# A change to a kernel

A Trainium2 kernel in Tile. Each change is traced through the code before it is run; then its result is given, and at the end why.

## The inputs

From the reference program:

~~~python
kernel_name = 'mk_decoder_postln_d1_seqx_r4_81aeb2'
~~~

The reference program's inputs, by name, type and shape:

~~~text
x: float32 [8, 112, 256]
ctx_1024: float32 [8, 375, 256]
mask_1x1xSxS2_ik0: int32 [1, 1, 112, 375]
L0_attn_w_qkv: float32 [256, 3072]
L0_attn_w_out: float32 [1024, 256]
L0_attn_b_out: float32 [256]
L0_xattn_Wq: float32 [256, 256]
L0_xattn_bq: float32 [256]
L0_xattn_Wk: float32 [256, 256]
L0_xattn_bk: float32 [256]
L0_xattn_Wv: float32 [256, 256]
L0_xattn_bv: float32 [256]
L0_xattn_Wo: float32 [256, 256]
L0_xattn_bo: float32 [256]
L0_ffn_up: float32 [8, 512, 256]
L0_ffn_gate: float32 [8, 512, 256]
L0_ffn_down: float32 [8, 256, 512]
L0_ffn_router: float32 [8, 256]
L0_ffn_w_up_s: float32 [512, 256]
L0_ffn_w_gate_s: float32 [512, 256]
L0_ffn_w_down_s: float32 [256, 512]
~~~

## The kernel

This version passes the check below.

~~~python
from contextlib import ExitStack
import concourse.bass as bass
import concourse.tile as tile
from concourse import mybir
from concourse.masks import make_identity
from concourse._compat import with_exitstack
F32 = mybir.dt.float32
I32 = mybir.dt.int32
AF = mybir.ActivationFunctionType
ALU = mybir.AluOpType
AX = mybir.AxisListType
P = 128
EPS = 1e-5
NEG = -1e30
BIG = 3.0e38
STEP = """
S0 c0 E0 F1 s0 c1 T00- T01- e0 S1 w0 F2 T02- E1 c2 s1 V0- T10- t00- e1 F3 T12- T11- c3 F4 c4 t01- w1
V1- F5 S2 k0 u0- t10- E2 t11+ S3 v0+ v1+ E3 T20+ T21+ o T22- T30+ F6 u1- k1+ T32- k3- V2- n q1 T31+
k2 q2 V3+
"""
FIRST = """
k5+ s0 e0 k7+ k6 w0 k4 u2+ s1 t00+ e1 u3+ t01+ k0 w1 c0 u1- v0+ c1 t10+ t11+ k2 v1+ o k1+ n c2 c3 z
q1 u0- q2 k3+ c4
"""
LAST = """
S0 E0 F1 a0- b0- F2 T00+ S1 E1 T01- T02+ F3 a1+ F4 T10- V0+ T12- T11- S2 V1- b1- F5 E2 b3- a2- r
T20- R T22- S3 E3 b2- T21+ a3- T30+ T31+ F6 T32+ V2+ V3+
"""
@with_exitstack
def decoder_layer(
    ctx: ExitStack,
    tc: tile.TileContext,
    x, xT, ctxT, mask,
    w_qkv, w_out, b_out,
    WqT, bq, WkT, bk, WvT, bv, WoT, bo,
    upT, gateT, downT, routerT, upsT, gatesT, downsT,
    out,
):
    nc = tc.nc
    B, S, D = x.shape
    NT = B * S
    S2 = ctxT.shape[1] // B
    KD = D // P
    INNER = w_out.shape[0]
    DH = 64
    NC = INNER // P
    XH, XD = 16, 16
    JT = 125
    NJ = S2 // JT
    E, _, H = upT.shape
    KH = H // P
    NTT = NT // P
    HB = B // 2
    HT = HB * S
    NG = 4
    NOV = (NT - 1) // P
    NS = E + NOV
    NOBODY = 1 << 20
    const = ctx.enter_context(tc.tile_pool(name="const", bufs=1))
    small = ctx.enter_context(tc.tile_pool(name="small", bufs=6))
    ps_sc = ctx.enter_context(tc.tile_pool(name="ps_sc", bufs=2, space=bass.MemoryType.PSUM))
    ps_t = ctx.enter_context(tc.tile_pool(name="ps_t", bufs=2, space=bass.MemoryType.PSUM))
    ps_m = ctx.enter_context(tc.tile_pool(name="ps_m", bufs=2, space=bass.MemoryType.PSUM))
    V, A, G = nc.vector, nc.scalar, nc.gpsimd
    def sc_tile():
        return ps_sc.tile([P, 2, 512], F32, tag="sc", name="sc")
    def t_tile():
        return ps_t.tile([P, 512], F32, tag="pt", name="pt")
    def m_tile():
        return ps_m.tile([P, 512], F32, tag="mm", name="mm")
    order = ExitStack()
    order.enter_context(tc.manual_schedule())
    xs_stack = ctx.enter_context(ExitStack())
    xc = xs_stack.enter_context(tc.tile_pool(name="xc", bufs=1, side="right"))
    xp = xs_stack.enter_context(tc.tile_pool(name="xp", bufs=2, side="right"))
    sa = ExitStack()
    ac = sa.enter_context(tc.tile_pool(name="ac", bufs=1))
    ap_ = sa.enter_context(tc.tile_pool(name="ap", bufs=2))
    xT_sb = ac.tile([P, KD, NT], F32, name="xT_sb")
    wqkv = [ac.tile([P, KD, INNER], F32, name=f"w{n}") for n in "qkv"]
    wo1 = ac.tile([P, NC, D], F32, name="wo1")
    bo1 = ac.tile([S, D], F32, name="bo1")
    xrec = const.tile([S, B, D + 1], F32, name="xrec")
    xres = xrec[:, :, 0:D]
    r = const.tile([S, B, D], F32, name="r")
    mv = const.tile([S, B, 2], F32, name="mv")
    x2T = const.tile([P, KD, NT], F32, name="x2T")
    lgs = const.tile([S, B, E], F32, name="lgs")
    rt = const.tile([P, KD, E], F32, name="rt")
    load = nc.sync.dma_start
    xT_v = xT.rearrange("(k p) n -> p k n", p=P)
    w_v = w_qkv.rearrange("(k p) n -> p k n", p=P)
    def load_w(start, n, c, width):
        start(out=wqkv[n][:, :, bass.ds(c, width)], in_=w_v[:, :, bass.ds(n * INNER + c, width)])
    load(out=xT_sb[:, :, 0 : 2 * S], in_=xT_v[:, :, 0 : 2 * S])
    load_w(A.dma_start, 0, 0, 256)
    load_w(load, 1, 0, 256)
    load_w(A.dma_start, 0, 256, 256)
    load_w(load, 1, 256, 256)
    for n in range(3):
        load_w(load, n, 512 if n < 2 else 0, 512)
    load_w(load, 2, 512, 512)
    wx = {n: xc.tile([P, KD, D], F32, name=f"wx{n}") for n in "qkvo"}
    bq_sb = xc.tile([P, KD], F32, name="bq_sb")
    bk_sb = xc.tile([P, KD], F32, name="bk_sb")
    bv_sb = xc.tile([JT, D], F32, name="bv_sb")
    bo2 = xc.tile([S, D], F32, name="bo2")
    mask_sb = xc.tile([S, S2], I32, name="mask_sb")
    ctx_v = ctxT.rearrange("(k p) n -> p k n", p=P)
    cTs = {}
    def load_context(b):
        cTs[b] = xp.tile([P, KD, S2], F32, tag="cT", name="cT")
        load(out=cTs[b], in_=ctx_v[:, :, bass.ts(b, S2)])
    load_context(0)
    for n, w in (("k", WkT), ("v", WvT)):
        load(out=wx[n], in_=w.rearrange("(k p) n -> p k n", p=P))
    load(out=bk_sb, in_=bk)
    load(out=bv_sb, in_=bv.partition_broadcast(JT))
    load(out=xT_sb[:, :, 2 * S :], in_=xT_v[:, :, 2 * S :])
    load(out=xres, in_=x.rearrange("b s d -> s b d"))
    load(out=bo1, in_=b_out.partition_broadcast(S))
    load(out=wo1, in_=w_out.rearrange("(c p) n -> p c n", p=P))
    load(out=wx["q"], in_=WqT.rearrange("(k p) n -> p k n", p=P))
    load(out=bq_sb, in_=bq)
    load(out=mask_sb, in_=mask[0, 0])
    load(out=bo2, in_=bo.partition_broadcast(S))
    wo_v = WoT.rearrange("(c i q d) n -> c q i d n", c=KD, i=4, q=2)
    for c in range(KD):
        for q in range(2):
            load(out=wx["o"][q * 64 : q * 64 + 64, c, :], in_=wo_v[c, q])
    load(out=rt, in_=routerT.rearrange("(k p) e -> p k e", p=P))
    ident = const.tile([P, P], F32, name="ident")
    make_identity(nc, ident)
    mhalf = const.tile([P, 1], F32, name="mhalf")
    G.memset(mhalf, -0.5)
    G.iota(
        xrec[:, :, D : D + 1].bitcast(I32), pattern=[[S, B], [0, 1]], base=0, channel_multiplier=1
    )
    par_i = const.tile([P, 1], I32, name="par_i")
    G.iota(par_i, pattern=[[0, 1]], base=0, channel_multiplier=1)
    V.tensor_scalar(par_i, par_i, 16, None, ALU.bitwise_and)
    hsel = const.tile([P, 2], F32, name="hsel")
    V.tensor_scalar(hsel[:, 1:2], par_i, 0.25 / 16, None, ALU.mult)
    V.tensor_scalar(hsel[:, 0:1], hsel[:, 1:2], -1.0, 0.25, ALU.mult, ALU.add)
    vcs = [xc.tile([JT, NJ, XH, 32], F32, name=f"vc{i}") for i in range(2)]
    for v in vcs:
        G.memset(v[:, :, :, XD:], 0.0)
        G.memset(v[:, :, :, XD : XD + 1], 1.0)
    oneh_ = const.tile([S, B + 1, E], F32, name="oneh")
    upto = const.tile([S, B + 1, E], F32, name="upto")
    G.memset(upto[:, 0, :], 0.0)
    G.memset(oneh_[:, B, :], 0.0)
    rank = const.tile([P, E], F32, name="rank")
    for e in range(E):
        G.memset(rank[:, e : e + 1], float(E - e))
    ones = const.tile([S, S], F32, name="ones")
    G.memset(ones, 1.0)
    before = const.tile([S, S], F32, name="before")
    G.affine_select(
        before, ones, pattern=[[1, S]], compare_op=ALU.is_gt, fill=0.0, base=0,
        channel_multiplier=-1,
    )
    xs_d = tc.dram_tile([NS * P, D + 1], F32, name="xs_d")
    zs_d = tc.dram_tile([NS * P, D], F32, name="zs_d")
    fill_sb = const.tile([P, D + 1], F32, name="fill_sb")
    G.memset(fill_sb, 0.0)
    G.memset(fill_sb[:, D : D + 1].bitcast(I32), NOBODY)
    cap = xc.tile([S, S2], F32, name="cap")
    bqh = xc.tile([P, 2, KD], F32, name="bqh")
    def constants_2(on):
        V.tensor_scalar(cap, mask_sb, 0.0, NEG, ALU.is_equal, ALU.mult)
        for par in range(2):
            V.tensor_scalar(bqh[:, par], bq_sb, hsel[:, par : par + 1], None, ALU.mult)
    def stats(dst, src):
        st = small.tile([P, 6], F32, tag="st", name="st")
        n = src.shape[0]
        V.bn_stats(st[:n], src)
        V.bn_aggr(dst, st[:n])
    def rstd_of(var):
        n = var.shape[0]
        rs = small.tile([P, 1], F32, tag="rs", name="rs")
        V.tensor_scalar(rs[:n], var, EPS, None, ALU.add)
        G.tensor_tensor(rs[:n], rs[:n], mhalf[:n], ALU.pow)
        return rs[:n]
    def normalize(dst, src, mean, rs):
        V.tensor_scalar(dst, src, mean, rs, ALU.subtract, ALU.mult)
    def transposed(dst, src):
        pt = t_tile()
        for k in range(KD):
            nc.tensor.transpose(pt[:, bass.ts(k, S)], src[:, bass.ts(k, P)], ident[:S, :S])
        A.copy(dst, pt[:, : KD * S].rearrange("p (k n) -> p k n", k=KD))
    def copy(on, dst, src):
        (V.tensor_copy if on == "+" else A.copy)(dst, src)
    def product(out_, pairs):
        for i, (lhsT, rhs) in enumerate(pairs):
            nc.tensor.matmul(out_, lhsT, rhs, start=(i == 0), stop=(i == len(pairs) - 1))
    def pieces_of(name, fs, into, at=0):
        into.update({f"{name}{at + i}": f for i, f in enumerate(fs)})
    qk, vs, kcs = {}, {}, {}
    def project(p, half):
        if half == 0:
            qk[p] = [ap_.tile([P, NC, 2 * S], F32, tag=n, name=n) for n in ("qT", "kT")]
        def piece(on, n, c):
            ps = m_tile()
            for i in range(2):
                product(
                    ps[:, bass.ts(i, 2 * S)],
                    [
                        (wqkv[n][:, k, bass.ts(c + i, P)], xT_sb[:, k, bass.ts(p, 2 * S)])
                        for k in range(KD)
                    ],
                )
            dst = qk[p][n][:, c : c + 2, :].rearrange("p c n -> p (c n)")
            if n == 0:
                A.activation(dst, ps[:, : 4 * S], AF.Copy, scale=DH**-0.5)
            else:
                copy(on, dst, ps[:, : 4 * S])
        c0 = half * NC // 2
        return [lambda on, n=n, c=c: piece(on, n, c) for c in (c0, c0 + 2) for n in range(2)]
    def values(b):
        vs[b] = ap_.tile([S, INNER], F32, tag="v", name="v")
        def piece(on, n):
            ps = m_tile()
            product(
                ps[:S, :],
                [
                    (xT_sb[:, k, bass.ts(b, S)], wqkv[2][:, k, bass.ts(n, 512)])
                    for k in range(KD)
                ],
            )
            copy(on, vs[b][:, bass.ts(n, 512)], ps[:S, :])
        return [lambda on, n=n: piece(on, n) for n in range(INNER // 512)]
    def context_keys_values(b):
        cT = cTs.pop(b)
        kc = kcs[b] = xp.tile([P, KD, S2], F32, tag="kc", name="kc")
        def keys(c):
            ps = m_tile()
            product(ps[:, :S2], [(wx["k"][:, k, bass.ts(c, P)], cT[:, k, :]) for k in range(KD)])
            A.activation(kc[:, c, :], ps[:, :S2], AF.Identity, bias=bk_sb[:, c : c + 1])
        def vals(t):
            ps = m_tile()
            product(
                ps[:JT, :D], [(cT[:, k, bass.ts(t, JT)], wx["v"][:, k, :]) for k in range(KD)]
            )
            V.tensor_tensor(
                vcs[b % 2][:, t, :, 0:XD],
                ps[:JT, :D].rearrange("p (h d) -> p h d", d=XD),
                bv_sb.rearrange("p (h d) -> p h d", d=XD),
                ALU.add,
            )
        return [lambda on, c=c: keys(c) for c in range(KD)] + [
            lambda on, t=t: vals(t) for t in range(NJ)
        ]
    class SelfAttention:
        def __init__(self, b):
            self.b, self.tok = b, bass.ds((b % 2) * S, S)
            self.aoT = ap_.tile([P, NC, S], F32, tag="aoT", name="aoT")
            self.pr, self.prT = {}, {}
        def scores(self, on, g):
            qT, kT = qk[self.b // 2]
            sc = sc_tile()
            for c in range(4):
                for j in range(2):
                    rows = slice(j * DH, (j + 1) * DH)
                    nc.tensor.matmul(
                        sc[:S, j, bass.ts(c, S)],
                        qT[rows, 4 * g + c, self.tok],
                        kT[rows, 4 * g + c, self.tok],
                        start=True,
                        stop=True,
                    )
            scv = self.scv = sc[:S, :, : 4 * S].rearrange("p j (c n) -> p j c n", c=4)
            self.mx = small.tile([S, 2, 4], F32, tag="mx", name="mx")
            V.tensor_reduce(self.mx, scv, AX.X, ALU.max)
        def exp(self, on, g):
            pr = self.pr[g] = ap_.tile([S, 2, 4, S], F32, tag="pr", name="pr")
            mx = self.mx.unsqueeze(3).to_broadcast([S, 2, 4, S])
            V.tensor_tensor(pr, self.scv, mx, ALU.subtract)
            A.activation(pr, pr, AF.Exp)
        def weights(self, on, g):
            pr = self.pr[g]
            den = small.tile([S, 2, 4], F32, tag="den", name="den")
            V.tensor_reduce(den, pr, AX.X, ALU.add)
            V.reciprocal(den, den)
            G.tensor_tensor(pr, pr, den.unsqueeze(3).to_broadcast([S, 2, 4, S]), ALU.mult)
        def transposes(self, on, g, j):
            if j == 0:
                self.prT[g] = ap_.tile([S, 2, 4, S], F32, tag="prT", name="prT")
            pt = t_tile()
            for c in range(4):
                nc.tensor.transpose(pt[:S, bass.ts(c, S)], self.pr[g][:, j, c, :], ident[:S, :S])
            copy(on, self.prT[g][:, j].rearrange("p c n -> p (c n)"), pt[:S, : 4 * S])
        def attend(self, on, g):
            ps = m_tile()
            for c in range(4):
                for j in range(2):
                    nc.tensor.matmul(
                        ps[j * DH : (j + 1) * DH, bass.ts(c, S)],
                        vs[self.b][:, bass.ds((2 * (4 * g + c) + j) * DH, DH)],
                        self.prT[g][:, j, c, :],
                        start=True,
                        stop=True,
                    )
            copy(on, self.aoT[:, 4 * g : 4 * g + 4, :].rearrange("p c n -> p (c n)"), ps[:, : 4 * S])
        def project(self, on):
            b = self.b
            G.tensor_tensor(xres[:, b, :], xres[:, b, :], bo1, ALU.add)
            ps = m_tile()
            product(ps[:S, :D], [(self.aoT[:, c, :], wo1[:, c, :]) for c in range(NC)])
            V.tensor_tensor(r[:, b, :], ps[:S, :D], xres[:, b, :], ALU.add)
            stats(mv[:, b, :], r[:, b, :])
            self.rs = rstd_of(mv[:, b, 1:2])
        def norm(self, on):
            b = self.b
            normalize(xres[:, b, :], r[:, b, :], mv[:, b, 0:1], self.rs)
    class CrossAttention:
        def __init__(self, b):
            self.b = b
            self.ex, self.exT, self.sc, self.nm = {}, {}, {}, {}
        def queries(self, on, part):
            (self.queries_1, self.queries_2)[part - 1]()
        def queries_1(self):
            self.x1T = xp.tile([P, KD, S], F32, tag="x1T", name="x1T")
            transposed(self.x1T, xres[:, self.b, :])
        def queries_2(self):
            G.tensor_tensor(xres[:, self.b, :], xres[:, self.b, :], bo2, ALU.add)
            ps = m_tile()
            for c in range(KD):
                product(
                    ps[:, bass.ts(c, S)],
                    [(wx["q"][:, k, bass.ts(c, P)], self.x1T[:, k, :]) for k in range(KD)],
                )
            self.qz = xp.tile([P, 2, KD, S], F32, tag="qz", name="qz")
            for par in range(2):
                V.scalar_tensor_tensor(
                    self.qz[:, par],
                    ps[:, : KD * S].rearrange("p (c n) -> p c n", c=KD),
                    hsel[:, par : par + 1],
                    bqh[:, par].unsqueeze(2).to_broadcast([P, KD, S]),
                    ALU.mult,
                    ALU.add,
                )
            self.avs = xp.tile([P, NG, S], F32, tag="avs", name="avs")
        def scores(self, on, g):
            c, par = divmod(g, 2)
            kc = kcs[self.b]
            sc = self.sc[g] = [sc_tile(), sc_tile()]
            for i in range(4):
                rows = slice(32 * i, 32 * i + 32)
                nc.tensor.matmul(
                    sc[i // 2][:S, i % 2, :S2], self.qz[rows, par, c, :], kc[rows, c, :],
                    start=True, stop=True,
                )
            self.ex[g] = xp.tile([S, 4, S2], F32, tag="ex", name="ex")
            self.nm[g] = small.tile([S, 4], F32, tag="nm", name="nm")
            self.exps(g, (0, 1))
        def exps(self, g, heads):
            ex, nm = self.ex[g], self.nm[g]
            for i in heads:
                V.tensor_tensor_reduce(
                    ex[:, i, :], self.sc[g][i // 2][:S, i % 2, :S2], cap, -1.0, BIG,
                    ALU.add, ALU.min, nm[:, i : i + 1],
                )
                A.activation(ex[:, i, :], ex[:, i, :], AF.Exp, bias=nm[:, i : i + 1], scale=-1.0)
        def exp(self, on, g):
            self.exps(g, (2, 3))
        def transposes(self, on, g, t):
            if t == 0:
                self.exT[g] = xp.tile([JT, NJ, 4 * S], F32, tag="exT", name="exT")
            pt = t_tile()
            for i in range(4):
                nc.tensor.transpose(
                    pt[:JT, bass.ts(i, S)], self.ex[g][:, i, bass.ts(t, JT)], ident[:S, :S]
                )
            copy(on, self.exT[g][:, t, :], pt[:JT, : 4 * S])
        def attend(self, on, g):
            c, par = divmod(g, 2)
            av = m_tile()
            for t in range(NJ):
                for i in range(4):
                    nc.tensor.matmul(
                        av[32 * i : 32 * i + 32, 0:S],
                        vcs[self.b % 2][:, t, 8 * c + 2 * i + par, :],
                        self.exT[g][:, t, bass.ts(i, S)],
                        start=(t == 0),
                        stop=(t == NJ - 1),
                    )
            copy(on, self.avs[:, g, :], av[:, 0:S])
        def finish(self, on, part):
            getattr(self, f"finish_{part}")()
        def finish_1(self):
            pt = t_tile()
            for g in range(NG):
                nc.tensor.transpose(pt[:S, bass.ts(g, P)], self.avs[:, g, :], ident)
            ptv = pt[:S, :].rearrange("p (h d) -> p h d", d=32)
            den = small.tile([S, XH], F32, tag="xden", name="xden")
            V.reciprocal(den.unsqueeze(2), ptv[:, :, XD : XD + 1])
            self.xo = xp.tile([S, D], F32, tag="xo", name="xo")
            V.tensor_tensor(
                self.xo.rearrange("p (h d) -> p h d", d=XD),
                ptv[:, :, 0:XD],
                den.unsqueeze(2).to_broadcast([S, XH, XD]),
                ALU.mult,
            )
        def finish_2(self):
            self.xoT = xp.tile([P, KD, S], F32, tag="xoT", name="xoT")
            transposed(self.xoT, self.xo)
        def finish_3(self):
            b = self.b
            ps = m_tile()
            product(ps[:S, :D], [(self.xoT[:, k, :], wx["o"][:, k, :]) for k in range(KD)])
            V.tensor_tensor(r[:, b, :], ps[:S, :D], xres[:, b, :], ALU.add)
            stats(mv[:, b, :], r[:, b, :])
            self.rs = rstd_of(mv[:, b, 1:2])
        def finish_4(self):
            b = self.b
            normalize(xres[:, b, :], r[:, b, :], mv[:, b, 0:1], self.rs)
        def finish_5(self):
            transposed(x2T[:, :, bass.ts(self.b, S)], xres[:, self.b, :])
        def finish_6(self):
            b = self.b
            lg = m_tile()
            product(lg[:S, :E], [(x2T[:, k, bass.ts(b, S)], rt[:, k, :]) for k in range(KD)])
            A.copy(lgs[:, b, :], lg[:S, :E])
    def step(s, table, pieces):
        own = SelfAttention(s) if s < B else None
        cross, old = crosses.get(s - 1), crosses.get(s - 2)
        if own is not None:
            crosses[s] = CrossAttention(s)
        for word in table.split():
            on = word[-1] if word[-1] in "+-" else ""
            word = word.strip("+-")
            if word in pieces:
                pieces.pop(word)(on)
                continue
            what, arg = word[0], [int(d) for d in word[1:]]
            whose = {"F": old, "q": crosses.get(s)}.get(what, cross if what in "SETV" else own)
            if whose is not None and what in PARTS:
                getattr(whose, PARTS[what])(on, *arg)
        assert not pieces, pieces
    PARTS = {
        "S": "scores", "E": "exp", "T": "transposes", "V": "attend", "F": "finish",
        "s": "scores", "e": "exp", "w": "weights", "t": "transposes", "v": "attend",
        "o": "project", "n": "norm", "q": "queries",
    }
    crosses = {}
    first = {}
    pieces_of("k", project(0, 0), first)
    pieces_of("k", project(0, 1), first, 4)
    for i in range(4):
        first.pop(f"k{i}")("+")
    pieces_of("u", values(0), first, 2)
    for s in range(B):
        if s + 1 < B:
            load_context(s + 1)
        if s == 1:
            load(
                out=xs_d[:, :].rearrange("(t p) d -> p t d", p=P),
                in_=fill_sb.unsqueeze(1).to_broadcast([P, NS, D + 1]),
            )
            load(
                out=zs_d[:, :].rearrange("(t p) d -> p t d", p=P),
                in_=fill_sb[:, 0:D].unsqueeze(1).to_broadcast([P, NS, D]),
            )
        pieces = first if s == 0 else {}
        pieces_of("c", context_keys_values(s), pieces)
        if s + 1 < B:
            pieces_of("u", values(s + 1), pieces)
        if s // 2 + 1 < B // 2:
            pieces_of("k", project(s // 2 + 1, s % 2), pieces)
        if s == 0:
            pieces["z"] = constants_2
        step(s, FIRST if s == 0 else STEP, pieces)
    sa.close()
    fc = ctx.enter_context(tc.tile_pool(name="fc", bufs=1))
    fp = ctx.enter_context(tc.tile_pool(name="fp", bufs=2))
    wp = ctx.enter_context(tc.tile_pool(name="wp", bufs=5))
    def load_weights(u, g, d):
        wg = wp.tile([P, KD, H], F32, tag="wg", name="wg")
        wu = wp.tile([P, KD, H], F32, tag="wu", name="wu")
        wd = wp.tile([P, KH, D], F32, tag="wd", name="wd")
        load(out=wg, in_=g.rearrange("(k p) h -> p k h", p=P))
        load(out=wu, in_=u.rearrange("(k p) h -> p k h", p=P))
        load(out=wd, in_=d.rearrange("(k p) c -> p k c", p=P))
        return wu, wg, wd
    def load_expert(e):
        return load_weights(*((upsT, gatesT, downsT) if e < 0 else (upT[e], gateT[e], downT[e])))
    weights = {e: load_expert(e) for e in range(-1, 4)}
    swu, swg, swd = weights.pop(-1)
    raw = {n: fc.tile([P, KH, HT], F32, name=f"raw_{n}") for n in "gu"}
    hS1 = fc.tile([P, KH, HT], F32, name="hS1")
    z = r
    def shared_raw(on, n, hc):
        w = swg if n == "g" else swu
        ps = m_tile()
        product(
            ps[:, :HT], [(w[:, k, bass.ts(hc, P)], x2T[:, k, 0:HT]) for k in range(KD)]
        )
        copy(on, raw[n][:, hc, :], ps[:, :HT])
    def shared_half(hc):
        ug = sc_tile()
        for i, w in enumerate((swu, swg)):
            product(
                ug[:, i, :HT], [(w[:, k, bass.ts(hc, P)], x2T[:, k, HT:]) for k in range(KD)]
            )
        sg = fp.tile([P, 512], F32, tag="sg", name="sg", bufs=3)
        A.activation(sg[:, :HT], ug[:, 1, :HT], AF.Silu)
        V.tensor_tensor(hS1[:, hc, :], ug[:, 0, :HT], sg[:, :HT], ALU.mult)
    def shared_down(b):
        h = raw["u"] if b < HB else hS1
        ps = m_tile()
        product(
            ps[:S, :D], [(h[:, hc, bass.ts(b % HB, S)], swd[:, hc, :]) for hc in range(KH)]
        )
        V.tensor_tensor(z[:, b, :], ps[:S, :D], xres[:, b, :], ALU.add)
    raw_pieces = {}
    for name, n in zip("ab", "gu"):
        pieces_of(name, [lambda on, n=n, hc=hc: shared_raw(on, n, hc) for hc in range(KH)], raw_pieces)
    def small_tile(name, shape=None, dt=F32):
        return fc.tile(shape or [S, B], dt, name=name)
    oneh = oneh_[:, 0:B, :]
    top, eid, nth, far = (small_tile(n) for n in ("top", "eid", "nth", "far"))
    tmp = small_tile("tmp", [S, B, E])
    near_i = small_tile("near_i", None, I32)
    sent = {}
    def to_places(dst, src, at, b):
        i = G.indirect_dma_start(
            out=dst[:, :],
            out_offset=bass.IndirectOffsetOnAxis(ap=at[:, b : b + 1], axis=0),
            in_=src,
            in_offset=None,
            bounds_check=NS * P - 1,
            oob_is_err=False,
        )
        for other in sent.setdefault(dst.name, []):
            tc.declare_no_dep(i.ins, other.ins, reason="distinct places")
        sent[dst.name].append(i)
    def route_1(b0, n):
        bs = slice(b0, b0 + n)
        best = top[:, bs].unsqueeze(2).to_broadcast([S, n, E])
        ranks = rank[:S].unsqueeze(1).to_broadcast([S, n, E])
        V.tensor_reduce(top[:, bs], lgs[:, bs], AX.X, ALU.max)
        V.tensor_tensor(oneh[:, bs], lgs[:, bs], best, ALU.is_equal)
        V.tensor_tensor(oneh[:, bs], oneh[:, bs], ranks, ALU.mult)
        V.tensor_reduce(top[:, bs], oneh[:, bs], AX.X, ALU.max)
        V.tensor_tensor(oneh[:, bs], oneh[:, bs], best, ALU.is_equal)
        for b in range(b0, b0 + n):
            V.tensor_tensor(upto[:, b + 1, :], upto[:, b, :], oneh[:, b, :], ALU.add)
        V.tensor_scalar(eid[:, bs], top[:, bs], -1.0, float(E), ALU.mult, ALU.add)
    def route_2(b0, n):
        bs = slice(b0, b0 + n)
        nb = n + (b0 + n == B)
        cnt = m_tile()
        for i, (m, v) in enumerate(((ones, upto), (before, oneh_))):
            nc.tensor.matmul(
                cnt[:S, : nb * E],
                m,
                v[:, b0 : b0 + nb].rearrange("p b e -> p (b e)"),
                start=(i == 0),
                stop=(i == 1),
            )
        cntv = cnt[:S, : nb * E].rearrange("p (b e) -> p b e", e=E)
        V.tensor_tensor(tmp[:, bs], cntv[:, 0:n], oneh[:, bs], ALU.mult)
        V.tensor_reduce(nth[:, bs], tmp[:, bs], AX.X, ALU.add)
        V.tensor_scalar(far[:, bs], nth[:, bs], float(P), float(NOBODY), ALU.is_ge, ALU.mult)
        V.tensor_tensor(far[:, bs], far[:, bs], nth[:, bs], ALU.add)
        V.scalar_tensor_tensor(near_i[:, bs], eid[:, bs], float(P), far[:, bs], ALU.mult, ALU.add)
        for b in range(b0, b0 + n):
            to_places(xs_d, xrec[:, b, :], near_i, b)
        return cntv
    raw_pieces["r"] = lambda on: route_1(0, B - 2)
    raw_pieces["R"] = lambda on: route_2(0, B - 2)
    step(B, LAST, raw_pieces)
    last = crosses[B - 1]
    last.finish_1()
    for hc in range(0, KH, 2):
        h = slice(hc, hc + 2)
        A.activation(raw["g"][:, h, :], raw["g"][:, h, :], AF.Silu)
    last.finish_2()
    for hc in range(0, KH, 2):
        h = slice(hc, hc + 2)
        V.tensor_tensor(raw["u"][:, h, :], raw["u"][:, h, :], raw["g"][:, h, :], ALU.mult)
    last.finish_3()
    shared_down(0)
    last.finish_4()
    shared_down(1)
    last.finish_5()
    shared_down(2)
    last.finish_6()
    xs_stack.close()
    route_1(B - 2, 2)
    shared_down(3)
    cntv = route_2(B - 2, 2)
    shared_half(0)
    extra_i = small_tile("extra_i", [S, E], I32)
    extra = small_tile("extra", [S, E])
    upto_e = small_tile("upto_e", [S, E])
    begin_e = small_tile("begin_e", [S, E])
    unit = small_tile("unit", [S, E])
    V.memset(unit, 1.0)
    V.tensor_scalar(extra_i, cntv[:, 2, :], 1.0, -1.0, ALU.max, ALU.add)
    V.tensor_scalar(extra_i, extra_i, 7, None, ALU.arith_shift_right)
    V.tensor_copy(extra, extra_i)
    V.tensor_tensor_scan(upto_e, unit, extra, 0.0, ALU.mult, ALU.add)
    V.tensor_tensor(begin_e, upto_e, extra, ALU.subtract)
    begin = small_tile("begin")
    nth_i = small_tile("nth_i", None, I32)
    over_i = small_tile("over_i", None, I32)
    over = small_tile("over")
    place = small_tile("place")
    place_i = small_tile("place_i", None, I32)
    beyond_i = small_tile("beyond_i", None, I32)
    V.tensor_tensor(tmp, oneh, begin_e.unsqueeze(1).to_broadcast([S, B, E]), ALU.mult)
    V.tensor_reduce(begin, tmp, AX.X, ALU.add)
    V.tensor_copy(nth_i, nth)
    V.tensor_scalar(over_i, nth_i, 7, None, ALU.arith_shift_right)
    V.tensor_copy(over, over_i)
    V.scalar_tensor_tensor(place, begin, float(E - 1), eid, ALU.add, ALU.subtract)
    V.tensor_tensor(place, place, over, ALU.add)
    V.scalar_tensor_tensor(place, over, 0.0, place, ALU.is_gt, ALU.mult)
    V.tensor_tensor(place, place, eid, ALU.add)
    V.tensor_tensor(place, place, over, ALU.subtract)
    V.scalar_tensor_tensor(place, place, float(P), nth, ALU.mult, ALU.add)
    V.tensor_copy(place_i, place)
    V.tensor_scalar(over, over, 0.0, float(NOBODY), ALU.is_equal, ALU.mult)
    V.tensor_tensor(beyond_i, place, over, ALU.add)
    shared_half(1)
    for b in range(HB):
        to_places(zs_d, z[:, b, :], place_i, b)
    whose = small_tile("whose", [1, NOV, E])
    whose_e = small_tile("whose_e", [1, NOV + 1])
    whose_i = small_tile("whose_i", [1, NOV + 1], I32)
    nth_tile = small_tile("nth_tile", [1, NOV])
    for i in range(NOV):
        V.memset(nth_tile[:, i : i + 1], float(i))
    V.tensor_tensor(
        whose,
        upto_e[0:1].unsqueeze(1).to_broadcast([1, NOV, E]),
        nth_tile.unsqueeze(2).to_broadcast([1, NOV, E]),
        ALU.is_le,
    )
    V.tensor_reduce(whose_e[:, 0:NOV], whose, AX.X, ALU.add)
    V.tensor_scalar(whose_e[:, 0:NOV], whose_e[:, 0:NOV], float(E - 1), None, ALU.min)
    V.tensor_copy(whose_e[:, NOV : NOV + 1], upto_e[0:1, E - 1 : E])
    V.tensor_copy(whose_i, whose_e)
    shared_half(2)
    shared_half(3)
    NF = E + 1
    gc = ctx.enter_context(tc.tile_pool(name="gc", bufs=1, side="right"))
    xs = gc.tile([P, NF, D + 1], F32, name="xs")
    zs = gc.tile([P, NF, D], F32, name="zs")
    def rows_of(d, t, n):
        return d[bass.ds(t * P, n * P), :].rearrange("(t p) d -> p t d", p=P)
    load(out=xs[:, 0:1, :], in_=rows_of(xs_d, 0, 1))
    load(out=xs[:, 1:3, :], in_=rows_of(xs_d, 1, 2))
    load(out=xs[:, 3:E, :], in_=rows_of(xs_d, 3, E - 3))
    for b in range(B):
        to_places(xs_d, xrec[:, b, :], beyond_i, b)
    load(out=xs[:, E, :], in_=xs_d[bass.ts(E, P), :])
    weights[4] = load_expert(4)
    for b in range(HB, B):
        shared_down(b)
        to_places(zs_d, z[:, b, :], place_i, b)
    load(out=zs[:, 0:3, :], in_=rows_of(zs_d, 0, 3))
    load(out=zs[:, 3:NF, :], in_=rows_of(zs_d, 3, NF - 3))
    class ExpertTile:
        def __init__(self, x_rows, z_rows, w):
            self.x, self.z = x_rows, z_rows
            self.wu, self.wg, self.wd = w
        def turn(self):
            pt = t_tile()
            for k in range(KD):
                nc.tensor.transpose(pt[:, bass.ts(k, P)], self.x[:, bass.ts(k, P)], ident)
            self.xT = fp.tile([P, KD, P], F32, tag="xsT", name="xsT")
            A.copy(self.xT.rearrange("p k n -> p (k n)"), pt[:, :D])
        def gate_up(self):
            ug = sc_tile()
            for i, w in ((1, self.wg), (0, self.wu)):
                for hc in range(KH):
                    product(
                        ug[:, i, bass.ts(hc, P)],
                        [(w[:, k, bass.ts(hc, P)], self.xT[:, k, :]) for k in range(KD)],
                    )
            sg = fp.tile([P, 512], F32, tag="sg", name="sg", bufs=3)
            A.activation(sg, ug[:, 1, :], AF.Silu)
            self.hT = fp.tile([P, KH, P], F32, tag="hT", name="hT")
            V.tensor_tensor(self.hT.rearrange("p k n -> p (k n)"), ug[:, 0, :], sg, ALU.mult)
        def down(self):
            ps = m_tile()
            product(ps[:, :D], [(self.hT[:, hc, :], self.wd[:, hc, :]) for hc in range(KH)])
            self.y = fp.tile([P, D], F32, tag="y", name="y", bufs=3)
            V.tensor_tensor(self.y, ps[:, :D], self.z, ALU.add)
            self.mv = small.tile([P, 2], F32, tag="ymv", name="ymv")
            stats(self.mv, self.y)
            self.rs = rstd_of(self.mv[:, 1:2])
        def store(self):
            normalize(self.y, self.y, self.mv[:, 0:1], self.rs)
            i = G.indirect_dma_start(
                out=out[:, :],
                out_offset=bass.IndirectOffsetOnAxis(ap=self.x[:, D : D + 1].bitcast(I32), axis=0),
                in_=self.y,
                in_offset=None,
                bounds_check=NT - 1,
                oob_is_err=False,
            )
            for other in sent.setdefault("out", []):
                tc.declare_no_dep(i.ins, other.ins, reason="distinct tokens")
            sent["out"].append(i)
    def load_extra(i):
        e = nc.sync.value_load(whose_i[0:1, i : i + 1], min_val=0, max_val=E - 1)
        return load_weights(upT[e], gateT[e], downT[e])
    tiles = []
    for t in range(NF):
        if t not in weights:
            weights[t] = load_expert(t) if t < E else load_extra(0)
        tiles.append(ExpertTile(xs[:, t, :], zs[:, t, :], weights.pop(t)))
        tiles[t].turn()
        if t > 0:
            tiles[t - 1].gate_up()
        if t > 1:
            tiles[t - 2].down()
        if t > 2:
            tiles[t - 3].store()
    tiles[NF - 1].gate_up()
    tiles[NF - 2].down()
    tiles[NF - 3].store()
    tiles[NF - 2].store()
    tiles[NF - 1].down()
    tiles[NF - 1].store()
    order.close()
    n_extra = nc.values_load(whose_i[0:1, NOV : NOV + 1], min_val=0, max_val=NOV)
    def more(i):
        if i == NOV:
            return
        with tc.If(n_extra > i):
            w = load_extra(i)
            x_rows = fp.tile([P, D + 1], F32, tag="xm", name="xm")
            z_rows = fp.tile([P, D], F32, tag="zm", name="zm")
            load(out=x_rows, in_=xs_d[bass.ts(E + i, P), :])
            load(out=z_rows, in_=zs_d[bass.ts(E + i, P), :])
            tile_ = ExpertTile(x_rows, z_rows, w)
            tile_.turn()
            tile_.gate_up()
            tile_.down()
            tile_.store()
            more(i + 1)
    more(1)
def kernel(**inputs):
    import numpy as np
    import concourse.bacc as bacc
    from concourse.bass_utils import run_bass_kernel_spmd
    a = {k: np.asarray(v) for k, v in inputs.items()}
    x, ctx_ = a["x"], a["ctx_1024"]
    B, S, D = x.shape
    def chunks(v):
        return v.reshape(-1, P).T
    laid = {
        "x": x,
        "xT": x.reshape(B * S, D).T,
        "ctxT": ctx_.reshape(-1, D).T,
        "mask": a["mask_1x1xSxS2_ik0"],
        "w_qkv": a["L0_attn_w_qkv"],
        "w_out": a["L0_attn_w_out"],
        "b_out": a["L0_attn_b_out"],
        "WqT": a["L0_xattn_Wq"].T,
        "bq": chunks(a["L0_xattn_bq"]),
        "WkT": a["L0_xattn_Wk"].T,
        "bk": chunks(a["L0_xattn_bk"]),
        "WvT": a["L0_xattn_Wv"].T,
        "bv": a["L0_xattn_bv"],
        "WoT": a["L0_xattn_Wo"].T,
        "bo": a["L0_xattn_bo"],
        "upT": a["L0_ffn_up"].transpose(0, 2, 1),
        "gateT": a["L0_ffn_gate"].transpose(0, 2, 1),
        "downT": a["L0_ffn_down"].transpose(0, 2, 1),
        "routerT": a["L0_ffn_router"].T,
        "upsT": a["L0_ffn_w_up_s"].T,
        "gatesT": a["L0_ffn_w_gate_s"].T,
        "downsT": a["L0_ffn_w_down_s"].T,
    }
    nc = bacc.Bacc("TRN2", target_bir_lowering=False, num_devices=1)
    arrays, args = {}, []
    for name, v in laid.items():
        v = np.ascontiguousarray(v)
        arrays[f"in_{name}"] = v
        args.append(
            nc.dram_tensor(f"in_{name}", v.shape, mybir.dt.from_np(v.dtype), kind="ExternalInput").ap()
        )
    args.append(nc.dram_tensor("out_0", (B * S, D), F32, kind="ExternalOutput").ap())
    with tile.TileContext(nc) as tc:
        decoder_layer(tc, *args)
    got = run_bass_kernel_spmd(nc, [arrays], core_ids=[0])
    return got.results[0]["out_0"].reshape(B, S, D)
~~~

## The check

Each version is built for the chip and then run in the instruction-level simulator with its race detector on. The run must end, and the outputs must be finite and agree with the reference within bounds. A version can fail by a data race, a semaphore race, a deadlock, NaN or inf, wrong values, a read of memory that it has not written, or a refusal by the build. The simulator fills memory that was never written with NaN and refuses most reads of bytes that still belong to an earlier tile. Tile gives a tile its slot at its first write; tiles of one tag take their slots in the order in which the code first writes them, while other ready work may be reordered; a deadlock over slots is found when the kernel is built.

## Change 1, to the kernel above

~~~diff
--- before.py
+++ after.py
@@ -11,20 +11,19 @@
 AX = mybir.AxisListType
 P = 128
 EPS = 1e-5
-NEG = -1e30
+NEG = -(2.0**100)
 BIG = 3.0e38
 STEP = """
-S0 c0 E0 F1 s0 c1 T00- T01- e0 S1 w0 F2 T02- E1 c2 s1 V0- T10- t00- e1 F3 T12- T11- c3 F4 c4 t01- w1
-V1- F5 S2 k0 u0- t10- E2 t11+ S3 v0+ v1+ E3 T20+ T21+ o T22- T30+ F6 u1- k1+ T32- k3- V2- n q1 T31+
-k2 q2 V3+
+S0 E0 F1 c0 F2 N0 s0 T0 X0 e0- c1 F3 S1 w0 E1 c2 V0- N1 t00- T1 X1 t01- F4 c3 s1 S2 E2 F5 c4 e1- V1-
+F6 k0 N2 w1 T2 X2 u0- S3 t10- E3 t11- v0- N3 v1- T3 X3 k1- u1- o V2- k3- n k2 q1 V3- q2
 """
 FIRST = """
-k5+ s0 e0 k7+ k6 w0 k4 u2+ s1 t00+ e1 u3+ t01+ k0 w1 c0 u1- v0+ c1 t10+ t11+ k2 v1+ o k1+ n c2 c3 z
+k5+ s0 e0- k7+ k6 w0 k4 u2+ s1 t00+ e1- u3+ t01+ k0 w1 c0 u1- v0+ c1 t10+ t11+ k2 v1+ o k1+ n c2 c3 z
 q1 u0- q2 k3+ c4
 """
 LAST = """
-S0 E0 F1 a0- b0- F2 T00+ S1 E1 T01- T02+ F3 a1+ F4 T10- V0+ T12- T11- S2 V1- b1- F5 E2 b3- a2- r
-T20- R T22- S3 E3 b2- T21+ a3- T30+ T31+ F6 T32+ V2+ V3+
+S0 E0 F1 a0- b0- F2 N0 T0 X0 S1 E1 F3 N1 a1+ F4 T1 X1 V0+ S2 E2 F5 b1- b3- N2 T2 X2 V1- F6 a2- r
+S3 E3 R b2- N3 a3- T3 X3 V2+ V3+
 """
 @with_exitstack
 def decoder_layer(
@@ -166,11 +165,34 @@
     G.memset(fill_sb, 0.0)
     G.memset(fill_sb[:, D : D + 1].bitcast(I32), NOBODY)
     cap = xc.tile([S, S2], F32, name="cap")
+    capT = xc.tile([JT, NJ * S], F32, name="capT")
     bqh = xc.tile([P, 2, KD], F32, name="bqh")
+    sel = const.tile([P, 2], F32, name="sel")
+    V.tensor_scalar(sel, hsel, 4.0, None, ALU.mult)
+    one = const.tile([P, 2], F32, name="one")
+    one_i = const.tile([P, 2], I32, name="one_i")
+    G.iota(one_i, pattern=[[0, 2]], base=0, channel_multiplier=1)
+    V.tensor_scalar(one_i, one_i, 31, None, ALU.bitwise_and)
+    for par in range(2):
+        V.tensor_scalar(one[:, par : par + 1], one_i[:, 0:1], 16.0 - 16 * par, None, ALU.is_equal)
+    bkh = xc.tile([P, 2, KD], F32, name="bkh")
+    for par in range(2):
+        V.tensor_scalar(
+            bkh[:, par], bk_sb, sel[:, par : par + 1], one[:, par : par + 1], ALU.mult, ALU.add
+        )
+    junk = xc.tile([S, S2], F32, name="junk")
+    nmx = [[xc.tile([S, 4, 32], F32, name=f"nm{p}{i}") for i in range(2)] for p in range(2)]
+    for p in range(2):
+        for n in nmx[p]:
+            G.memset(n, 0.0)
     def constants_2(on):
         V.tensor_scalar(cap, mask_sb, 0.0, NEG, ALU.is_equal, ALU.mult)
         for par in range(2):
             V.tensor_scalar(bqh[:, par], bq_sb, hsel[:, par : par + 1], None, ALU.mult)
+        pt = t_tile()
+        for t in range(NJ):
+            nc.tensor.transpose(pt[:JT, bass.ts(t, S)], cap[:, bass.ts(t, JT)], ident[:S, :S])
+        A.copy(capT, pt[:JT, : NJ * S])
     def stats(dst, src):
         st = small.tile([P, 6], F32, tag="st", name="st")
         n = src.shape[0]
@@ -232,11 +254,15 @@
         return [lambda on, n=n: piece(on, n) for n in range(INNER // 512)]
     def context_keys_values(b):
         cT = cTs.pop(b)
-        kc = kcs[b] = xp.tile([P, KD, S2], F32, tag="kc", name="kc")
+        kc = kcs[b] = xp.tile([P, 2, KD, S2], F32, tag="kc", name="kc")
         def keys(c):
             ps = m_tile()
             product(ps[:, :S2], [(wx["k"][:, k, bass.ts(c, P)], cT[:, k, :]) for k in range(KD)])
-            A.activation(kc[:, c, :], ps[:, :S2], AF.Identity, bias=bk_sb[:, c : c + 1])
+            for par in range(2):
+                A.activation(
+                    kc[:, par, c, :], ps[:, :S2], AF.Identity,
+                    bias=bkh[:, par, c : c + 1], scale=sel[:, par : par + 1],
+                )
         def vals(t):
             ps = m_tile()
             product(
@@ -251,36 +277,50 @@
         return [lambda on, c=c: keys(c) for c in range(KD)] + [
             lambda on, t=t: vals(t) for t in range(NJ)
         ]
+    def heads_of(sc):
+        return sc[:S, : 4 * S].rearrange("p (c n) -> p c n", c=4)
     class SelfAttention:
         def __init__(self, b):
             self.b, self.tok = b, bass.ds((b % 2) * S, S)
             self.aoT = ap_.tile([P, NC, S], F32, tag="aoT", name="aoT")
-            self.pr, self.prT = {}, {}
+            self.pr, self.prT, self.den, self.summed = {}, {}, {}, {}
         def scores(self, on, g):
             qT, kT = qk[self.b // 2]
-            sc = sc_tile()
+            sc = self.sc = [t_tile(), t_tile()]
             for c in range(4):
                 for j in range(2):
                     rows = slice(j * DH, (j + 1) * DH)
                     nc.tensor.matmul(
-                        sc[:S, j, bass.ts(c, S)],
+                        sc[j][:S, bass.ts(c, S)],
                         qT[rows, 4 * g + c, self.tok],
                         kT[rows, 4 * g + c, self.tok],
                         start=True,
                         stop=True,
                     )
-            scv = self.scv = sc[:S, :, : 4 * S].rearrange("p j (c n) -> p j c n", c=4)
-            self.mx = small.tile([S, 2, 4], F32, tag="mx", name="mx")
-            V.tensor_reduce(self.mx, scv, AX.X, ALU.max)
+            self.nm = small.tile([S, 2, 4], F32, tag="smx", name="smx")
+            for j in range(2):
+                V.tensor_reduce(self.nm[:, j], heads_of(sc[j]), AX.X, ALU.max, negate=True)
         def exp(self, on, g):
             pr = self.pr[g] = ap_.tile([S, 2, 4, S], F32, tag="pr", name="pr")
-            mx = self.mx.unsqueeze(3).to_broadcast([S, 2, 4, S])
-            V.tensor_tensor(pr, self.scv, mx, ALU.subtract)
-            A.activation(pr, pr, AF.Exp)
+            self.den[g] = small.tile([S, 2, 4], F32, tag="den", name="den")
+            self.summed[g] = on == "-"
+            for j in range(2):
+                sc = heads_of(self.sc[j])
+                if on == "-":
+                    for c in range(4):
+                        A.activation(
+                            pr[:, j, c], sc[:, c], AF.Exp, bias=self.nm[:, j, c : c + 1],
+                            accum_out=self.den[g][:, j, c : c + 1],
+                        )
+                else:
+                    nm = self.nm[:, j].unsqueeze(2).to_broadcast([S, 4, S])
+                    V.tensor_tensor(pr[:, j], sc, nm, ALU.add)
+                    A.activation(pr[:, j], pr[:, j], AF.Exp)
         def weights(self, on, g):
             pr = self.pr[g]
-            den = small.tile([S, 2, 4], F32, tag="den", name="den")
-            V.tensor_reduce(den, pr, AX.X, ALU.add)
+            den = self.den[g]
+            if not self.summed[g]:
+                V.tensor_reduce(den, pr, AX.X, ALU.add)
             V.reciprocal(den, den)
             G.tensor_tensor(pr, pr, den.unsqueeze(3).to_broadcast([S, 2, 4, S]), ALU.mult)
         def transposes(self, on, g, j):
@@ -316,7 +356,7 @@
     class CrossAttention:
         def __init__(self, b):
             self.b = b
-            self.ex, self.exT, self.sc, self.nm = {}, {}, {}, {}
+            self.exT, self.sc, self.scT, self.qm = {}, {}, {}, {}
         def queries(self, on, part):
             (self.queries_1, self.queries_2)[part - 1]()
         def queries_1(self):
@@ -348,31 +388,52 @@
             for i in range(4):
                 rows = slice(32 * i, 32 * i + 32)
                 nc.tensor.matmul(
-                    sc[i // 2][:S, i % 2, :S2], self.qz[rows, par, c, :], kc[rows, c, :],
+                    sc[i // 2][:S, i % 2, :S2], self.qz[rows, par, c, :], kc[rows, par, c, :],
                     start=True, stop=True,
                 )
-            self.ex[g] = xp.tile([S, 4, S2], F32, tag="ex", name="ex")
-            self.nm[g] = small.tile([S, 4], F32, tag="nm", name="nm")
-            self.exps(g, (0, 1))
-        def exps(self, g, heads):
-            ex, nm = self.ex[g], self.nm[g]
+            self.maxima(g, (0, 1))
+        def maxima(self, g, heads):
+            c, par = divmod(g, 2)
             for i in heads:
+                at = 16 - 16 * par
                 V.tensor_tensor_reduce(
-                    ex[:, i, :], self.sc[g][i // 2][:S, i % 2, :S2], cap, -1.0, BIG,
-                    ALU.add, ALU.min, nm[:, i : i + 1],
+                    junk, self.sc[g][i // 2][:S, i % 2, :S2], cap, -1.0, BIG,
+                    ALU.add, ALU.min, nmx[par][c][:, i, at : at + 1],
                 )
-                A.activation(ex[:, i, :], ex[:, i, :], AF.Exp, bias=nm[:, i : i + 1], scale=-1.0)
-        def exp(self, on, g):
-            self.exps(g, (2, 3))
-        def transposes(self, on, g, t):
-            if t == 0:
-                self.exT[g] = xp.tile([JT, NJ, 4 * S], F32, tag="exT", name="exT")
+        def max_2(self, on, g):
+            self.maxima(g, (2, 3))
+        def queries_less_max(self, on, g):
+            c, par = divmod(g, 2)
             pt = t_tile()
-            for i in range(4):
-                nc.tensor.transpose(
-                    pt[:JT, bass.ts(i, S)], self.ex[g][:, i, bass.ts(t, JT)], ident[:S, :S]
-                )
-            copy(on, self.exT[g][:, t, :], pt[:JT, : 4 * S])
+            nc.tensor.transpose(
+                pt[:, 0:S], nmx[par][c].rearrange("p h d -> p (h d)"), ident[:S, :S]
+            )
+            self.qm[g] = xp.tile([P, S], F32, tag="qm", name="qm")
+            V.tensor_tensor(self.qm[g], pt[:, 0:S], self.qz[:, par, c, :], ALU.add)
+        def transposed_scores(self, on, g):
+            c, par = divmod(g, 2)
+            kc = kcs[self.b]
+            sc = self.scT[g] = [sc_tile(), sc_tile()]
+            for t in range(NJ):
+                for i in range(4):
+                    rows = slice(32 * i, 32 * i + 32)
+                    nc.tensor.matmul(
+                        sc[i // 2][:JT, i % 2, bass.ts(t, S)],
+                        kc[rows, par, c, bass.ts(t, JT)],
+                        self.qm[g][rows, :],
+                        start=True, stop=True,
+                    )
+            self.exT[g] = xp.tile([JT, 4, NJ * S], F32, tag="exT", name="exT")
+            self.exps(g, 0)
+        def exps(self, g, half):
+            dst = self.exT[g][:, 2 * half : 2 * half + 2, :]
+            V.tensor_tensor(
+                dst, self.scT[g][half][:JT, :, : NJ * S],
+                capT.unsqueeze(1).to_broadcast([JT, 2, NJ * S]), ALU.add,
+            )
+            A.activation(dst, dst, AF.Exp)
+        def exp_2(self, on, g):
+            self.exps(g, 1)
         def attend(self, on, g):
             c, par = divmod(g, 2)
             av = m_tile()
@@ -381,7 +442,7 @@
                     nc.tensor.matmul(
                         av[32 * i : 32 * i + 32, 0:S],
                         vcs[self.b % 2][:, t, 8 * c + 2 * i + par, :],
-                        self.exT[g][:, t, bass.ts(i, S)],
+                        self.exT[g][:, i, bass.ts(t, S)],
                         start=(t == 0),
                         stop=(t == NJ - 1),
                     )
@@ -434,13 +495,16 @@
                 pieces.pop(word)(on)
                 continue
             what, arg = word[0], [int(d) for d in word[1:]]
-            whose = {"F": old, "q": crosses.get(s)}.get(what, cross if what in "SETV" else own)
+            whose = {"F": old, "q": crosses.get(s)}.get(what, cross if what in CROSS else own)
             if whose is not None and what in PARTS:
                 getattr(whose, PARTS[what])(on, *arg)
         assert not pieces, pieces
+    CROSS = {
+        "S": "scores", "E": "max_2", "N": "queries_less_max", "T": "transposed_scores",
+        "X": "exp_2", "V": "attend",
+    }
     PARTS = {
-        "S": "scores", "E": "exp", "T": "transposes", "V": "attend", "F": "finish",
-        "s": "scores", "e": "exp", "w": "weights", "t": "transposes", "v": "attend",
+        **CROSS, "F": "finish", "s": "scores", "e": "exp", "w": "weights", "t": "transposes", "v": "attend",
         "o": "project", "n": "norm", "q": "queries",
     }
     crosses = {}
~~~

### Trace

1. The diff, in order.
- `NEG` becomes -(2^100). `STEP`, `FIRST` and `LAST` get new words (`N`, `T`, `X`) and `e0-`/`e1-`.
- New xc/const tiles: `capT`, `sel`, `one`, `one_i`, `bkh`, `junk`, four `nmx`.
- `constants_2` transposes `cap` through a `pt` tile.
- `kc` gains a parity dimension, with a per-parity scale and bias.
- Self scores move from one `sc` tile to two `pt` tiles, and `exp` gets an accumulating form.
- Cross scores are computed a second time transposed, through `qm`; `ex` is gone and `exT` is laid out [JT, 4, NJ*S].
- Dispatch goes by `CROSS`.

2. Shapes. `T00 T01 T02` in the old table give NJ=3, so S2=375. XH*XD=256 gives D=256 and KD=2. The two 512-wide loads give INNER=1024, and `shared_down(0..3)` before `range(HB, B)` gives HB=4, B=8. 4*S fits 512, so S is at most 128 and NJ*S at most 384. `sc[i//2][:JT, i%2, ts(t,S)]` stays inside one 2 KiB bank. PSUM holds 2*2+2+2=8 banks, as before.

3. Does the fold of the maximum hit the right row? For par=0, `one` is 1 where (p & 31)==16, where `sel[:,0]`=0, so `kc[:,0]` there is 0*k+(0*bk+1)=1. `qz[:,0]` there is 0, so the first scores are unchanged. `nmx[0][c][:, i, 16]` transposes to partition 32i+16, the same row. For par=1, `at`=0 and the row is 32i, where `hsel[:,1]`=0. The product is therefore q·k + (-max), as wanted. Closed.

4. A fully masked row: s-2^100 rounds to -2^100 and nm=+2^100. The transposed product rounds to 2^100, and adding `capT` gives 0, so exp gives 1, as the old form did. A mixed row gives exp of about -2^100, which is 0. `BIG` stays above 2^100. Finite values throughout.

5. Who writes the new tiles before they are read? `sel` comes from `hsel`, written above it. `bkh` reads `bk_sb`, loaded earlier. `nmx` is memset in full, then single columns are rewritten. `capT` is written in `z` at step 0, and its first reader is X0 or T0 at step 1. `junk` is only ever written. `den[g]` is written whole by eight `accum_out` columns under `-`, and by the reduce otherwise; every printed `e` has `-`. `cap` is written before its transposes. Closed.

6. Row tiles. The Trainium skill's PSUM page says two row tiles must not write one bank together. In `transposed_scores`, i=0..3 go to (tile 0, bank 0), (0,1), (1,0), (1,1), one bank each. In self scores, j=0 and j=1 have their own `pt` tiles. GpSimd touches only SBUF in the new lines (memset and iota). Closed.

7. Space per partition: kc grows by 2*3000=6000 B. `ex` leaves with 2*6000=12000 B. The new tiles add at most about 2048 (nmx)+1500 (junk)+1536 (capT)+1024 (qm) B. The sum shrinks.

8. `sc` slots (2). In `STEP`: S0 takes both and after E0 both are free; T0 takes both and after X0 both are free; S1/E1, T1/X1, S2/E2, T2/X2, S3/E3 and T3/X3 alternate, with no self use any more. `LAST` has the same alternation. Closed.

9. `pt` slots (2). Now `sc = self.sc = [t_tile(), t_tile()]` takes both from `s` until the activations of `e`. Which words between `s` and `e` need a `pt` tile?
- `FIRST`, `s0 e0-`: none.
- `FIRST`, `s1 t00+ e1-`: `transposes` asks for one. PE waits for e1's activations. The copy is on VectorE (`+`), while e1- runs only on ScalarE and needs only s1's matmuls and its reduce, traced before. So ScalarE can run e1- and PE goes on. A release that lies later in the code is not fatal in itself: `load_expert(4)` already waits for `swd` readers in later `shared_down(b)`.
- `STEP`, `s0 T0 X0 e0-`: T0 and X0 use `sc` only. Closed.
- `STEP`, `s1 S2 E2 F5 c4 e1-`: F5 is `finish_5`, which calls `transposed`, which calls `t_tile()`.

10. Follow F5 at s=2, the first step where `old` exists (crosses[0]). s1's matmuls fill both `pt` slots. S2 and E2 use `sc`. F5's first transpose needs a `pt` slot, so PE waits until one of s1's tiles is released. That release needs the four `A.activation(pr[:, j, c], sc[:, c], ...)` of e1-. F5 ends with `A.copy(dst, pt[...])` on ScalarE, and this copy stands before e1- in the code.

11. Is that a cycle? In code order on ScalarE, the copy waits for PE's transposes, the transposes wait for e1's activations, and the activations stand behind the copy in the same queue. The Trainium skill's PSUM page states that the ScalarE queue is strict FIFO. With the order as written it never moves, at steps 2 to 7. The difference from `t00+` is exactly the engine of the copy: `transposed` always uses `A.copy`. The way out is that the scheduler puts e1's activations, ready after s1, ahead of the copy. The whole region lies inside `tc.manual_schedule()`, and the tables exist to fix the order; its body is not printed. If ready work may still move, the cycle dissolves.

12. Remaining places. Step 1 has `old` None, so F5 is skipped. `LAST` has no own attention, so F5 there finds free slots. N, t and z words elsewhere come with no scores tile held. `qm` (2 bufs) is read by its T before the next N pair.

13. Forecast. Arithmetic, banks, writes and space close. The one fault is F5 between `s1` and `e1-`: both `pt` slots are held by readers queued behind F5's own ScalarE copy. Under the written order this is a slot deadlock at step 2, found when the kernel is built. It is avoided only if the schedule reorders ScalarE, which leaves real doubt.

Verdict before the run: it deadlocks (chance of passing: 42 in 100).

### Result

The version deadlocked.

~~~text
DeadlockException: Deadlock detected!
Tile cT_1246 (needed by I-1247, InstDMACopy from kernel.py::112) is waiting for a slot of tag 'cT' (without tag= or offset=, a tile's tag is its name) of pool 'xp' (bufs=2); all of that tag's slots are held by cT_457, cT_835.
Tile pt_1026 (needed by I-1027, InstMatmult from kernel.py::212) is waiting for a slot of tag 'pt' (without tag= or offset=, a tile's tag is its name) of pool 'ps_t' (bufs=2); all of that tag's slots are held by pt_1003, pt_1004.
If the tiles on a line above must be live at the same time, raise bufs= for their tag or give some of them another tag.
  line 854, in kernel: with tile.TileContext(nc) as tc:
~~~

## Trying a fix

Steps 9 to 11 found it. Pt_1003 and pt_1004 are s1's score tiles at step 2; pt_1026, 22 numbers on after s1, S2 and E2, is F5's `transposed` tile. cT_1246, context 4, waits likely because c4 stands behind F5. F5 must follow `e1-`.

~~~diff
--- before.py
+++ after.py
@@ -15,5 +15,5 @@
 BIG = 3.0e38
 STEP = """
-S0 E0 F1 c0 F2 N0 s0 T0 X0 e0- c1 F3 S1 w0 E1 c2 V0- N1 t00- T1 X1 t01- F4 c3 s1 S2 E2 F5 c4 e1- V1-
+S0 E0 F1 c0 F2 N0 s0 T0 X0 e0- c1 F3 S1 w0 E1 c2 V0- N1 t00- T1 X1 t01- F4 c3 s1 S2 E2 c4 e1- F5 V1-
 F6 k0 N2 w1 T2 X2 u0- S3 t10- E3 t11- v0- N3 v1- T3 X3 k1- u1- o V2- k3- n k2 q1 V3- q2
 """
~~~

With F5 after `e1-`, the activations that free both `pt` slots stand ahead of F5's `A.copy` on ScalarE, and F5 still follows F4 and precedes F6. In `STEP`, only `sc` and `mm` tiles are now asked for between `s` and `e`. `t00+` in `FIRST` copies on VectorE, and the reported wait lies beyond it. The remaining risk is a second fault in the new transposed scores that the deadlock hid, such as wrong values; no count or space total changes. Chance of passing: 85 in 100.

The patched version passed the check.

The run confirms that moving `F5` past `e1-` cures the fault and that no second fault was hidden; the patched version was not run on a chip. The change stays whole, and only `F5`'s chance to precede `e1-` is given up. The forecast's "only `sc` and `mm` tiles" holds for PSUM alone, since `T0` also asks for an `exT` tile. `FIRST` keeps `t00+` between `s1` and `e1-`, which passes.

## Why change 1 failed

A slot is released only after its tile's last reader. If that reader stands in an in-order queue behind an instruction that needs the slot, itself or through the tile that it reads, the wait cannot end. The queue rule is the one that step 11 takes from the Trainium skill's PSUM page; that ScalarE work kept the code's order is borne out by the result. Before the change, self scores sat in an `sc` tile and `e1` preceded `F5`, so no `pt` slot was held there.

On a chip. The build stops while the instructions are being ordered, so no program exists and nothing reaches a chip.

The trace in hindsight. Steps 9 to 11 decided it and hold. Step 9's distinction also holds: `FIRST`'s `s1 t00+ e1-`, whose copy is on VectorE, stands unedited in the patched version, which passed. Step 7 does not follow from its own figures: 6000+2048+1500+1536+1024 comes to 12108 B, above the 12000 B that `ex` frees, so they do not show that the sum shrinks; no run reported a fault of space. Step 11 left open whether ready ScalarE work may move ahead, resting on the unprinted body of `manual_schedule`; the result settles that `e1-` was not moved before the copy here.

To carry over. When a change moves long-held tiles to a tag with few slots under a manual order, list every request for that tag between their first write and last read. For each request that finds no slot free, check whether its writer, or anything that waits for that tile, stands in any engine's queue ahead of a releasing reader or of work that this reader needs.
